# Self-attention pipeline of layer 1: splitting the rounding of the exponentials between the scalar and GpSimd engines, regrouping the scalar engine's query/key copies, and reordering the vector engine's remainder step

A Trainium2 kernel in raw Bass, reviewed for correctness before it was run.

## The reference

~~~python
import numpy as np
import jax
import jax.numpy as jnp
def _softmax(x, axis=-1):
    return jax.nn.softmax(x, axis=axis)
def _gelu(x):
    return jax.nn.gelu(x, approximate=True)
def _silu(x):
    return jax.nn.silu(x)
def _sigmoid(x):
    return jax.nn.sigmoid(x)
def _layernorm(x, axis=-1, eps=1e-05):
    m = jnp.mean(x, axis=axis, keepdims=True)
    v = jnp.var(x, axis=axis, keepdims=True)
    return (x - m) / jnp.sqrt(v + eps)
def _scatter_add(tgt, idx, src, axis=0):
    return tgt.at[idx].add(src)
def _segment_sum(src, seg, n):
    return jax.ops.segment_sum(src, seg, n)
kernel_name = 'mk_xattn_seq_d2_seqx_r4_da6764'
def setup_inputs(seed: int=0):
    np.random.seed(seed)
    _w = jnp.asarray
    def _rec_inputs():
        import jax
        import jax.numpy as jnp
        _rk = jax.random.key(seed)
        x = -0.0002928 + 1 * jax.random.normal(jax.random.fold_in(_rk, 1), (8, 512, 256), jnp.float32)
        _lenS = 512 - jax.random.randint(jax.random.fold_in(_rk, 7), (8,), 0, max(1, 512 // 4) + 1, jnp.int32)
        _lenS2 = 64 - jax.random.randint(jax.random.fold_in(_rk, 8), (8,), 0, max(1, 64 // 4) + 1, jnp.int32)
        _ctx_768P = jax.random.normal(jax.random.fold_in(_rk, 11), (8, 16, 192), jnp.float32)
        _ctx_768c = jax.random.dirichlet(jax.random.fold_in(_rk, 511), 0.3 * jnp.ones((16,), jnp.float32), (8, 64))
        _ctx_768t = jnp.einsum('bsk,bkd->bsd', _ctx_768c, _ctx_768P)
        _ctx_768t = _ctx_768t * jax.lax.rsqrt(jnp.mean(jnp.square(_ctx_768t)) + 1e-12) * 0.953939
        ctx_768 = 2.09791e-05 + 1.00001 * (_ctx_768t + 0.3 * jax.random.normal(jax.random.fold_in(_rk, 611), (8, 64, 192), jnp.float32))
        return (x, ctx_768)
    x, ctx_768 = _rec_inputs()
    def _L0_xattn_setup():
        import jax, jax.numpy as jnp
        import numpy as np
        DIM1, DIM2, H = (256, 192, 16)
        HID = 4 * DIM1
        EPS = 1e-05
        def layernorm(x, w, b):
            mu = jnp.mean(x, axis=-1, keepdims=True)
            var = jnp.mean((x - mu) ** 2, axis=-1, keepdims=True)
            return (x - mu) * jax.lax.rsqrt(var + EPS) * w + b
        key = jax.random.key(seed)
        ks = jax.random.split(key, 12)
        s1 = 1.0 / np.sqrt(DIM1)
        s2 = 1.0 / np.sqrt(DIM2)
        sh = 1.0 / np.sqrt(HID)
        return {'x': jax.random.normal(ks[0], (4, 256, DIM1), jnp.float32), 'y': jax.random.normal(ks[1], (4, 256, DIM2), jnp.float32), 'ln1_w': jnp.ones((DIM1,), jnp.float32), 'ln1_b': jnp.zeros((DIM1,), jnp.float32), 'ln2_w': jnp.ones((DIM2,), jnp.float32), 'ln2_b': jnp.zeros((DIM2,), jnp.float32), 'ln3_w': jnp.ones((DIM1,), jnp.float32), 'ln3_b': jnp.zeros((DIM1,), jnp.float32), 'Wq': jax.random.uniform(ks[2], (DIM1, DIM1), jnp.float32, -s1, s1), 'Wkv': jax.random.uniform(ks[3], (DIM2, 2 * DIM1), jnp.float32, -s2, s2), 'Wproj': jax.random.uniform(ks[4], (DIM1, DIM1), jnp.float32, -s1, s1), 'bproj': jnp.zeros((DIM1,), jnp.float32), 'W1': jax.random.uniform(ks[5], (DIM1, HID), jnp.float32, -s1, s1), 'b1': jnp.zeros((HID,), jnp.float32), 'W2': jax.random.uniform(ks[6], (HID, DIM1), jnp.float32, -sh, sh), 'b2': jnp.zeros((DIM1,), jnp.float32)}
    _L0_xattn_all = _L0_xattn_setup()
    _L0_xattn_in = {k: v for k, v in _L0_xattn_all.items() if k in ('ln1_w', 'ln1_b', 'ln2_w', 'ln2_b', 'ln3_w', 'ln3_b', 'Wq', 'Wkv', 'Wproj', 'bproj', 'W1', 'b1', 'W2', 'b2')}
    del _L0_xattn_all
    def _L1_xattn_setup():
        import jax, jax.numpy as jnp
        import numpy as np
        HEADS = 16
        D_HEAD = 64
        EPS = 1e-05
        def _ln(x, g, b):
            m = jnp.mean(x, axis=-1, keepdims=True)
            v = jnp.var(x, axis=-1, keepdims=True)
            return (x - m) * jax.lax.rsqrt(v + EPS) * g + b
        def _attn(xq, xc, Wq, Wk, Wv, Wo, bo):
            B, N, _ = xq.shape
            S = xc.shape[1]
            q = (xq @ Wq).reshape(B, N, HEADS, D_HEAD)
            k = (xc @ Wk).reshape(B, S, HEADS, D_HEAD)
            v = (xc @ Wv).reshape(B, S, HEADS, D_HEAD)
            scale = D_HEAD ** (-0.5)
            scores = jnp.einsum('bnhd,bshd->bhns', q, k) * scale
            attn = jax.nn.softmax(scores, axis=-1)
            out = jnp.einsum('bhns,bshd->bnhd', attn, v).reshape(B, N, HEADS * D_HEAD)
            return out @ Wo + bo
        def _geglu_ff(x, Wp, bp, Wf, bf):
            h = x @ Wp + bp
            a, gate = jnp.split(h, 2, axis=-1)
            return a * jax.nn.gelu(gate, approximate=False) @ Wf + bf
        key = jax.random.key(seed)
        ks = jax.random.split(key, 16)
        dim, ctx, inner, ffin = (256, 192, HEADS * D_HEAD, 4 * 256)
        def w(k, i, o):
            return jax.random.normal(k, (i, o), jnp.float32) * i ** (-0.5)
        inp = {'x': jax.random.normal(ks[0], (4, 512, dim), jnp.float32), 'context': jax.random.normal(ks[1], (4, 77, ctx), jnp.float32), 'Wq1': w(ks[2], dim, inner), 'Wk1': w(ks[3], dim, inner), 'Wv1': w(ks[4], dim, inner), 'Wo1': w(ks[5], inner, dim), 'bo1': jnp.zeros((dim,), jnp.float32), 'Wq2': w(ks[6], dim, inner), 'Wk2': w(ks[7], ctx, inner), 'Wv2': w(ks[8], ctx, inner), 'Wo2': w(ks[9], inner, dim), 'bo2': jnp.zeros((dim,), jnp.float32), 'Wp': w(ks[10], dim, 2 * ffin), 'bp': jnp.zeros((2 * ffin,), jnp.float32), 'Wf': w(ks[11], ffin, dim), 'bf': jnp.zeros((dim,), jnp.float32), 'g1': jnp.ones((dim,), jnp.float32), 'b1': jnp.zeros((dim,), jnp.float32), 'g2': jnp.ones((dim,), jnp.float32), 'b2': jnp.zeros((dim,), jnp.float32), 'g3': jnp.ones((dim,), jnp.float32), 'b3': jnp.zeros((dim,), jnp.float32)}
        return inp
    _L1_xattn_all = _L1_xattn_setup()
    _L1_xattn_in = {k: v for k, v in _L1_xattn_all.items() if k in ('Wq1', 'Wk1', 'Wv1', 'Wo1', 'bo1', 'Wq2', 'Wk2', 'Wv2', 'Wo2', 'bo2', 'Wp', 'bp', 'Wf', 'bf', 'g1', 'b1', 'g2', 'b2', 'g3', 'b3')}
    del _L1_xattn_all
    return {'x': x, 'ctx_768': ctx_768, 'L0_xattn_ln1_w': _L0_xattn_in['ln1_w'], 'L0_xattn_ln1_b': _L0_xattn_in['ln1_b'], 'L0_xattn_ln2_w': _L0_xattn_in['ln2_w'], 'L0_xattn_ln2_b': _L0_xattn_in['ln2_b'], 'L0_xattn_ln3_w': _L0_xattn_in['ln3_w'], 'L0_xattn_ln3_b': _L0_xattn_in['ln3_b'], 'L0_xattn_Wq': _L0_xattn_in['Wq'], 'L0_xattn_Wkv': _L0_xattn_in['Wkv'], 'L0_xattn_Wproj': _L0_xattn_in['Wproj'], 'L0_xattn_bproj': _L0_xattn_in['bproj'], 'L0_xattn_W1': _L0_xattn_in['W1'], 'L0_xattn_b1': _L0_xattn_in['b1'], 'L0_xattn_W2': _L0_xattn_in['W2'], 'L0_xattn_b2': _L0_xattn_in['b2'], 'L1_xattn_Wq1': _L1_xattn_in['Wq1'], 'L1_xattn_Wk1': _L1_xattn_in['Wk1'], 'L1_xattn_Wv1': _L1_xattn_in['Wv1'], 'L1_xattn_Wo1': _L1_xattn_in['Wo1'], 'L1_xattn_bo1': _L1_xattn_in['bo1'], 'L1_xattn_Wq2': _L1_xattn_in['Wq2'], 'L1_xattn_Wk2': _L1_xattn_in['Wk2'], 'L1_xattn_Wv2': _L1_xattn_in['Wv2'], 'L1_xattn_Wo2': _L1_xattn_in['Wo2'], 'L1_xattn_bo2': _L1_xattn_in['bo2'], 'L1_xattn_Wp': _L1_xattn_in['Wp'], 'L1_xattn_bp': _L1_xattn_in['bp'], 'L1_xattn_Wf': _L1_xattn_in['Wf'], 'L1_xattn_bf': _L1_xattn_in['bf'], 'L1_xattn_g1': _L1_xattn_in['g1'], 'L1_xattn_b1': _L1_xattn_in['b1'], 'L1_xattn_g2': _L1_xattn_in['g2'], 'L1_xattn_b2': _L1_xattn_in['b2'], 'L1_xattn_g3': _L1_xattn_in['g3'], 'L1_xattn_b3': _L1_xattn_in['b3']}
def reference(x, ctx_768, L0_xattn_ln1_w, L0_xattn_ln1_b, L0_xattn_ln2_w, L0_xattn_ln2_b, L0_xattn_ln3_w, L0_xattn_ln3_b, L0_xattn_Wq, L0_xattn_Wkv, L0_xattn_Wproj, L0_xattn_bproj, L0_xattn_W1, L0_xattn_b1, L0_xattn_W2, L0_xattn_b2, L1_xattn_Wq1, L1_xattn_Wk1, L1_xattn_Wv1, L1_xattn_Wo1, L1_xattn_bo1, L1_xattn_Wq2, L1_xattn_Wk2, L1_xattn_Wv2, L1_xattn_Wo2, L1_xattn_bo2, L1_xattn_Wp, L1_xattn_bp, L1_xattn_Wf, L1_xattn_bf, L1_xattn_g1, L1_xattn_b1, L1_xattn_g2, L1_xattn_b2, L1_xattn_g3, L1_xattn_b3):
    import jax
    import jax.numpy as jnp
    def _L0_xattn_ref(x, y, ln1_w, ln1_b, ln2_w, ln2_b, ln3_w, ln3_b, Wq, Wkv, Wproj, bproj, W1, b1, W2, b2):
        import jax, jax.numpy as jnp
        import numpy as np
        DIM1, DIM2, H = (256, 192, 16)
        HID = 4 * DIM1
        EPS = 1e-05
        def layernorm(x, w, b):
            mu = jnp.mean(x, axis=-1, keepdims=True)
            var = jnp.mean((x - mu) ** 2, axis=-1, keepdims=True)
            return (x - mu) * jax.lax.rsqrt(var + EPS) * w + b
        B, N1, C1 = x.shape
        hd = C1 // H
        scale = hd ** (-0.5)
        xn = layernorm(x, ln1_w, ln1_b)
        yn = layernorm(y, ln2_w, ln2_b)
        q = (xn @ Wq).reshape(B, N1, H, hd).transpose(0, 2, 1, 3)
        kv = (yn @ Wkv).reshape(B, y.shape[1], 2, H, hd)
        k = kv[:, :, 0].transpose(0, 2, 1, 3)
        v = kv[:, :, 1].transpose(0, 2, 1, 3)
        attn = jax.nn.softmax(jnp.einsum('bhqd,bhkd->bhqk', q, k) * scale, axis=-1)
        o = jnp.einsum('bhqk,bhkd->bhqd', attn, v).transpose(0, 2, 1, 3).reshape(B, N1, C1)
        x = x + (o @ Wproj + bproj)
        h = jax.nn.gelu(layernorm(x, ln3_w, ln3_b) @ W1 + b1, approximate=False)
        x = x + (h @ W2 + b2)
        return x
    def _L1_xattn_ref(x, context, Wq1, Wk1, Wv1, Wo1, bo1, Wq2, Wk2, Wv2, Wo2, bo2, Wp, bp, Wf, bf, g1, b1, g2, b2, g3, b3):
        import jax, jax.numpy as jnp
        import numpy as np
        HEADS = 16
        D_HEAD = 64
        EPS = 1e-05
        def _ln(x, g, b):
            m = jnp.mean(x, axis=-1, keepdims=True)
            v = jnp.var(x, axis=-1, keepdims=True)
            return (x - m) * jax.lax.rsqrt(v + EPS) * g + b
        def _attn(xq, xc, Wq, Wk, Wv, Wo, bo):
            B, N, _ = xq.shape
            S = xc.shape[1]
            q = (xq @ Wq).reshape(B, N, HEADS, D_HEAD)
            k = (xc @ Wk).reshape(B, S, HEADS, D_HEAD)
            v = (xc @ Wv).reshape(B, S, HEADS, D_HEAD)
            scale = D_HEAD ** (-0.5)
            scores = jnp.einsum('bnhd,bshd->bhns', q, k) * scale
            attn = jax.nn.softmax(scores, axis=-1)
            out = jnp.einsum('bhns,bshd->bnhd', attn, v).reshape(B, N, HEADS * D_HEAD)
            return out @ Wo + bo
        def _geglu_ff(x, Wp, bp, Wf, bf):
            h = x @ Wp + bp
            a, gate = jnp.split(h, 2, axis=-1)
            return a * jax.nn.gelu(gate, approximate=False) @ Wf + bf
        x = _attn(_ln(x, g1, b1), _ln(x, g1, b1), Wq1, Wk1, Wv1, Wo1, bo1) + x
        x = _attn(_ln(x, g2, b2), context, Wq2, Wk2, Wv2, Wo2, bo2) + x
        x = _geglu_ff(_ln(x, g3, b3), Wp, bp, Wf, bf) + x
        return x
    x = _L0_xattn_ref(x, ctx_768, L0_xattn_ln1_w, L0_xattn_ln1_b, L0_xattn_ln2_w, L0_xattn_ln2_b, L0_xattn_ln3_w, L0_xattn_ln3_b, L0_xattn_Wq, L0_xattn_Wkv, L0_xattn_Wproj, L0_xattn_bproj, L0_xattn_W1, L0_xattn_b1, L0_xattn_W2, L0_xattn_b2)
    x = _L1_xattn_ref(x, ctx_768, L1_xattn_Wq1, L1_xattn_Wk1, L1_xattn_Wv1, L1_xattn_Wo1, L1_xattn_bo1, L1_xattn_Wq2, L1_xattn_Wk2, L1_xattn_Wv2, L1_xattn_Wo2, L1_xattn_bo2, L1_xattn_Wp, L1_xattn_bp, L1_xattn_Wf, L1_xattn_bf, L1_xattn_g1, L1_xattn_b1, L1_xattn_g2, L1_xattn_b2, L1_xattn_g3, L1_xattn_b3)
    return x
_drawn_inputs = setup_inputs
def setup_inputs(seed=0):
    import zlib
    import numpy as np
    out = dict(_drawn_inputs(seed))
    spreads = {'L0_xattn_ln1_w': (1.0, 0.6),
     'L0_xattn_ln1_b': (0.0, 2.0),
     'L0_xattn_ln2_w': (1.0, 0.2),
     'L0_xattn_ln2_b': (0.0, 0.1),
     'L0_xattn_ln3_w': (1.0, 0.2),
     'L0_xattn_ln3_b': (0.0, 0.271),
     'L0_xattn_bproj': (0.0, 0.1),
     'L0_xattn_b1': (0.0, 0.1),
     'L0_xattn_b2': (0.0, 0.1),
     'L1_xattn_bo1': (0.0, 0.1),
     'L1_xattn_bo2': (0.0, 0.1),
     'L1_xattn_bp': (0.0, 0.1),
     'L1_xattn_bf': (0.0, 0.1),
     'L1_xattn_g1': (1.0, 0.2),
     'L1_xattn_b1': (0.0, 0.1),
     'L1_xattn_g2': (1.0, 0.2),
     'L1_xattn_b2': (0.0, 0.334),
     'L1_xattn_g3': (1.0, 0.2),
     'L1_xattn_b3': (0.0, 0.1)}
    factors = {}
    for name, (base, spread) in spreads.items():
        noise = np.random.default_rng([zlib.crc32(name.encode()), seed]).standard_normal(out[name].shape)
        drawn = base * np.exp(spread * noise) if base else spread * noise
        out[name] = jnp.asarray(drawn.astype(out[name].dtype))
    for name, factor in factors.items():
        out[name] = (out[name] * factor).astype(out[name].dtype)
    return out
~~~

## The kernel before

This version passed the check below.

Parts that the change does not touch are left out, as marked.

~~~python
import numpy as np
import concourse.bass as bass
from concourse import mybir
from concourse.alu_op_type import AluOpType as ALU
from contextlib import ExitStack
from dataclasses import dataclass
FP = mybir.dt.float32
FR = mybir.dt.float32r
ACT = mybir.ActivationFunctionType
AX = mybir.AxisListType
NB, NT, C, CC, NK, FF = 8, 512, 256, 192, 64, 1024
EPS = 1e-5
P_LN1W, P_LN1B, P_LN2W, P_LN2B, P_LN3W, P_LN3B = 0, 2, 4, 6, 8, 10
P_G1, P_B1, P_G2, P_B2, P_G3, P_B3 = 12, 14, 16, 18, 20, 22
P_FB1, P_FBP, NPAR = 24, 32, 48
K_ID, NCON = 0, 128
NR, NF, NALL = 20480, 3616, 29064
def constants():
    return np.eye(128, dtype=np.float32)
class Event:
    def __init__(self, sem, base, step):
        self.sem, self.base, self.step = sem, base, step
# ... lines 23 to 72 left out
def build(nc, x, ctx_in, par, con, bias, wts, out):
    es = ExitStack()
    with es:
        R = es.enter_context(nc.sbuf_tensor("R", [128, NR], FR))
        F = es.enter_context(nc.sbuf_tensor("F", [128, NF], FP))
        PS = es.enter_context(nc.psum_tensor("PS", [128, 4096], FP))
        xs = nc.dram_tensor("xs", [NB, NT, C], FP, kind="Internal").ap()
        sd = nc.dram_tensor("sd", [4, 4096], FP, kind="Internal").ap()
        gd = nc.dram_tensor("gd", [NB, 128, 8, 256], FP, kind="Internal").ap()
        vd = nc.dram_tensor("vd", [NB, 128, 8, 256], FP, kind="Internal").ap()
        gd2 = nc.dram_tensor("gd2", [2, 128, 8, 2, 256], FP, kind="Internal").ap()
        vd2 = nc.dram_tensor("vd2", [2, 128, 8, 2, 256], FP, kind="Internal").ap()
        sems, counts = {}, {}
        def event(name, count, step=1):
            if name not in sems:
                sems[name] = es.enter_context(nc.semaphore(name))
# ... lines 89 to 92 left out
        def steps(name):
            return Steps(es.enter_context(nc.semaphore(name)))
# ... lines 95 to 103 left out
        def transposes(o, v, k, n=128):
            for q in range(4):
                last = nc.tensor.transpose(o[0:n, 128 * q:128 * q + 128], v[:, q, 128 * k:128 * k + n], ident)
            return last
        def act_copy(o, i, **k):
            return nc.scalar.activation(o, i, ACT.Identity, **k)
        def pool_copy(o, i):
            return nc.gpsimd.tensor_scalar(o, i, 1.0, 1.0, ALU.mult, ALU.mult)
        def dve_rest(o, i, hi):
# ... lines 113 to 144 left out
        BUFS = {0: (0, 2, 3, 4, 1), 2: (1, 0), 3: (1, 2, 3, 4, 0)}
        BEFORE = {2: 0, 3: 2}
# ... lines 147 to 156 left out
        def xbuf(st, b):
            return XB[st][b % len(BUFS[st])]
        def sp_load(st, b, src):
            i = x_at(st, b)
            sp.wait_ge(x_out[i], store_no[st, b] - 1)
            if st:
                sp.wait_ge(x_out[x_at(BEFORE[st], b)], store_no[BEFORE[st], b])
            nc.sync.dma_start(xbuf(st, b), view(src, b)).then_inc(x_in[i].sem, 16)
        def sp_store(st, b, dst, added, n):
            sp.wait_ge(added, n)
            nc.sync.dma_start(view(dst, b), xbuf(st, b)).then_inc(x_out[x_at(st, b)].sem, 16)
        def sp_bias(i):
            sp.wait_ge(x_bias, 8 * i - 1)
            nc.sync.dma_start(brow, bias[i].partition_broadcast(128)).then_inc(bias_in.sem, 16)
        def ln_stats(src, n):
            dve.wait_ge(par_in, 1)
            for q in range(4):
# ... lines 174 to 184 left out
        def ln_pool_rstd(k):
# ... lines 186 to 188 left out
            nc.gpsimd.tensor_tensor(rstd, ve, mhalf, ALU.pow).then_inc(ln_rstd.sem, 1)
        def ln_scale(k, src, n):
            dve.wait_ge(ln_rstd, k)
            dve.wait_ge(ln_nl, k - 1)
# ... lines 193 to 195 left out
            m.then_inc(ln_unit.sem, 1)
        def ln_scale_act(k, src):
            act.wait_ge(ln_shift, k - 1)
            act.wait_ge(ln_nl, k - 1)
# ... lines 200 to 226 left out
        def ln_split_pool(k, to):
            pool.wait_ge(ln_aff, 2 * k + 1)
            pool_copy(to[0], xf).then_inc(ln_nh.sem, 1)
            pool.wait_ge(ln_nh, k)
            pool_rest(to[1], xf, to[0]).then_inc(ln_nl.sem, 1)
# ... lines 232 to 264 left out
        def sp_weight(jobs, i):
# ... lines 266 to 268 left out
            if before:
                sp.wait_ge(w_lo_pool if before[-1].by_pool else w_lo_dve, before[-1].rest)
            nc.sync.dma_start(jobs[i].stage, jobs[i].src).then_inc(w_in[jobs[i].port].sem, 16)
        def dve_weight(job):
            dve.wait_ge(w_in[job.port], job.load)
            nc.vector.tensor_copy(job.hi, job.stage).then_inc(w_hi.sem, 1)
            dve_weight_rest(job)
        def act_weight(job):
            act.wait_ge(w_in[job.port], job.load)
            act_copy(job.hi, job.stage).then_inc(w_hi.sem, 1)
        def dve_weight_rest(job):
            if not job.by_pool:
# ... lines 281 to 288 left out
        with nc.sbuf_tensor("Y", [128, 2048], FR) as y:
            yn = Area(y, 2048).pair(2, NT)
            with nc.sbuf_tensor("R0", [128, 6528], FR) as r, nc.sbuf_tensor("F0", [128, 6144], FP) as g:
# ... lines 292 to 294 left out
                with nc.sbuf_tensor("S0", [128, 4096], FP) as stage5_at:
                    stage5 = Area(stage5_at, 4096).take(4096)
                with nc.sbuf_tensor("S1", [128, 4096], FR) as split5:
                    gr5, vr5 = [[shaped(split5, 2048 * k + 1024 * i, (2, 2, 256)) for i in range(2)] for k in range(2)]
                cT = ns[1]
            with nc.sbuf_tensor("R1", [128, 18816], FR) as r, nc.sbuf_tensor("F1", [128, 8200], FP) as g:
                ra, fa = Area(r, 18816), Area(g, 8200)
                KT, Q1 = ra.take(2, 2, NT), ra.pair(2, NT)
                VB = [ra.take(1168) for _ in range(2)]
# ... lines 304 to 314 left out
        with nc.sbuf_tensor("R3", [128, 24576], FR) as r, nc.sbuf_tensor("F3", [128, NALL - 24576], FP) as g:
# ... lines 316 to 323 left out
            OA, OB = wk[:, 2048:2560], wk[:, 2560:3072]
# ... lines 325 to 327 left out
        with (nc.sbuf_tensor("R4", [128, p3_at], FR) as r, nc.sbuf_tensor("F4", [128, 6144], FP) as g,
              nc.sbuf_tensor("R5", [128, 4096], FR) as r2, nc.sbuf_tensor("F5", [128, 2048], FP) as g2,
              nc.sbuf_tensor("R6", [128, 2048], FR) as r3, nc.sbuf_tensor("F6", [128, NALL - p3_at - 14336], FP) as g3):
# ... lines 331 to 336 left out
            PT = ra.pair(8, 128)
# ... lines 338 to 343 left out
        XB = {0: X1, 2: [X0[1], X0[0]], 3: X4}
# ... lines 345 to 445 left out
        def act_products():
            for k, n in ((0, 128), (1, 64)):
                act.wait_ge(ctx_tr, k)
                act_copy(cT[0][0:n, k, :], bank(k)[0:n, :]).then_inc(ctx_hi.sem, 1)
            for job in g0[:4]:
                act_weight(job)
# ... lines 452 to 462 left out
            for s in range(9):
                p = s - 1
                if s < 8:
                    act.wait_ge(kt5_mm, s)
                    act.wait_ge(g5_mm, 2 * (s - 2) + 1)
                    act_copy(kt5[s % 2][0], bank(0)).then_inc(kt5_hi.sem, 1)
                    act.wait_ge(vt5_mm, s)
                    act.wait_ge(vw5_mm, 4 * (s - 2) + 3)
# ... lines 471 to 476 left out
                if p >= 0:
                    wait_weights(act, "k2", "q2", "v2", "o2")
                    act.wait_ge(g5_out[p % 2], p // 2 - 1)
                    act.wait_ge(g5_mm, 2 * p)
                    act_copy(g5_view(gs5[p % 2], 0), g5_bank(0)).then_inc(g5_act.sem, 1)
                    act_copy(g5_view(gr5[p % 2][:, :, 0, :], 0), g5_bank(0, 0, 2)).then_inc(g5_hi.sem, 1)
                    act.wait_ge(g5_mm, 2 * p + 1)
                    act_copy(g5_view(gr5[p % 2][:, :, 0, :], 1), g5_bank(1, 0, 2)).then_inc(g5_hi.sem, 1)
                    act.wait_ge(vw5_out[p % 2], p // 2 - 1)
                    for i in (0, 2):
                        act.wait_ge(vw5_mm, 4 * p + i)
                        act_copy(vs5[p % 2][:, 2 * i:2 * i + 2, :], vw5_bank(i)).then_inc(vw5_act.sem, 1)
                    act.wait_ge(vw5_mm, 4 * p + 3)
                    act_copy(vr5[p % 2][:, :, 0, :], vw5_bank(3)).then_inc(vw5_hi.sem, 1)
        def dve_products():
            cx = xt[:, :, 0:CC]
# ... lines 493 to 620 left out
        def pe_attention0():
# ... lines 622 to 655 left out
            def output(m_):
# ... lines 657 to 664 left out
                m.then_inc(av0_mm.sem, 1)
            def project(m_):
                pe.wait_ge(o0_lo, m_)
                wait_weights(pe, "proj")
# ... lines 669 to 740 left out
        def act_attention0():
            def query(b):
                for g in range(2):
                    act.wait_ge(q0_mm, 2 * b + g)
                    act.wait_ge(sc0_mm, 4 * b - 1)
                    act_copy(Q1[0][:, g, :], bank(g)).then_inc(q0_hi.sem, 1)
            def value(b):
                act.wait_ge(v0_mm, b)
                act.wait_ge(v0_zero, 0)
                act.wait_ge(av0_mm, 2 * b - 1)
                for a in range(2):
                    for g in range(2):
                        to, src = values_at(VB[0], a, g)
                        m = act_copy(to, src)
                m.then_inc(v0_hi.sem, 1)
            def turned(c, half):
                act.wait_ge(t0_mm, 2 * c + half)
                act.wait_ge(av0_mm, c // 2 - 1)
                act_copy(turned0_at(PT1[0], c, half), quarter(bank(turn_bank[half]))).then_inc(t0_hi.sem, 1)
            def gelus(n):
                m_ = n % 8
# ... lines 762 to 769 left out
            for g in range(2):
                act.wait_ge(kt_mm, g)
                act_copy(KT[:, 0, g, :], bank(4 + g)).then_inc(kt_hi.sem, 1)
            query(0)
            value(0)
            for i in loop0:
# ... lines 776 to 798 left out
                if i % 2 == 1 and ok((i - 3) // 2, 2 * NB):
                    m_ = (i - 3) // 2
                    act.wait_ge(av0_mm, m_)
                    act.wait_ge(o0_mm, m_ - 1)
                    act_copy(OT1[0], bank(3)).then_inc(o0_hi.sem, 1)
                if i % 4 == 2 and ok((i - 2) // 4, NB) and i > 2:
                    value((i - 2) // 4)
# ... lines 806 to 812 left out
        def dve_attention0():
# ... lines 814 to 819 left out
            def value(b):
                dve.wait_ge(v0_hi, b)
                for a in range(2):
                    for g in range(2):
                        to, src = values_at(VB[1], a, g)
                        m = dve_rest(to, src, values_at(VB[0], a, g)[0])
                m.then_inc(v0_lo.sem, 1)
            def turned(c, half):
# ... lines 828 to 838 left out
            def differences(c):
# ... lines 840 to 842 left out
                nc.vector.tensor_tensor(heads(E1[c % 3]), heads(bank(0, 2)), mx4.unsqueeze(2).to_broadcast([128, 16, 64]),
                                        ALU.subtract).then_inc(sc0_sub.sem, 1)
            def rests(n):
                dve.wait_ge(h_hi, n)
                dve_rest(h1[n % 3][1], hf1[n % 3], h1[n % 3][0]).then_inc(h_lo.sem, 1)
# ... lines 848 to 854 left out
            for i in loop0:
# ... lines 856 to 868 left out
                if ok(n - 2, NM):
                    rests(n - 2)
                if ok(i, N0):
                    largest(i)
# ... lines 873 to 880 left out
                if ok(n - 1, NM):
                    rests(n - 1)
                if i % 4 == 3 and ok(i // 4 + 1, NB):
                    query(i // 4 + 1)
# ... lines 885 to 906 left out
        def pool_attention0():
            def rounds(n):
                pool.wait_ge(gelu, n)
                pool.wait_ge(down_mm, n - 3)
                pool_copy(h1[n % 3][0], hf1[n % 3]).then_inc(h_hi.sem, 1)
            pool.wait_ge(kt5_mm, 7)
            nc.gpsimd.memset(f32(slot[3]), 0.0).then_inc(k0_zero.sem, 1)
# ... lines 914 to 953 left out
        def after_attention0(queue):
            queue.wait_ge(down_mm, NM - 1)
            queue.wait_ge(gelu, NM - 1)
            queue.wait_ge(w_lo_dve, [j.rest for j in g3 if not j.by_pool][-1])
            queue.wait_ge(w_lo_pool, [j.rest for j in g3 if j.by_pool][-1])
            queue.wait_ge(h_lo, NM - 1)
            for b in (6, 7):
                queue.wait_ge(x_out[x_at(0, b)], store_no[0, b])
        N3 = 8 * NB
        loop3 = range(-1, N3 + 4)
        W3q, W3k, W3v, W3o = place("q1"), place("k1"), place("v1"), place("o1")
        top, low = slice(0, 64), slice(64, 128)
        v3_set = event("v_set", 1)
        m3_set = event("m_set", 1)
        qk_mm, q3_hi, q3_lo = event("qk_mm", 2 * N3), event("q_hi", 2 * N3), event("q_lo", 2 * N3)
        k3_hi, k3_dup, k3_lo = event("k_hi", 2 * N3), event("k_set", 2 * N3), event("k_lo", 2 * N3)
        k3_clear, k3_zero = event("k_clear", 2), event("k_zero", 2)
        v3_mm, v3_hi, v3_lo = event("v_mm", N3), event("v_hi", N3), event("v_lo", N3)
        b3_mm, b3_max = event("b_mm", 4 * N3), event("b_max", 4 * N3)
        nm3_mm, nm3_neg = event("nm_mm", N3), event("nm_neg", N3)
        c3_mm, e3 = event("c_mm", 4 * N3), event("exp", 4 * N3)
        p3_hi, p3_lo = event("p_hi", 4 * N3), event("p_lo", 4 * N3)
        d3_mm, d3_sum, d3_out = event("d_mm", 4 * N3), event("d_sum", N3), event("d_out", N3)
        rec3, mul3, o3_hi, o3_lo = event("rec", N3), event("o_mul", N3), event("o_hi", N3), event("o_lo", N3)
        o3_mm, o3_add = event("o_mm", N3), event("x_add", N3)
        sum3 = [event(f"sum_in{i}", N3, 16) for i in range(2)]
        out3 = [event(f"rec_out{i}", N3 // 2, 16) for i in range(2)]
        in3 = [event(f"rec_in{i}", N3, 16) for i in range(2)]
        g_in, v_in = [[event(f"{n}_in{i}", NB // 2, 16) for i in range(2)] for n in ("g", "v")]
        g_hi, g_lo, vw_hi, vw_lo = [event(n, 2 * NB - 4) for n in ("g_hi", "g_lo", "vw_hi", "vw_lo")]
        def sp_keys(b):
            to = f32(g_b[b % 2]).rearrange("p a h k w -> p a h (k w)")
            if b < 2:
                nc.sync.dma_start(to, gd2[b]).then_inc(g_in[b].sem, 16)
            else:
                nc.sync.dma_start(to[:, :, 1, :], gd[b]).then_inc(g_in[b % 2].sem, 16)
        def sp_values(b):
            if b < 2:
                nc.sync.dma_start(f32(vw_b[b]), vd2[b]).then_inc(v_in[b].sem, 16)
            else:
# ... lines 994 to 1004 left out
        def act_keys(b, half):
            act.wait_ge(g_in[b % 2], b // 2)
            v = g_b[b % 2][:, 4 * half:4 * half + 4]
            act_copy(v[:, :, 0], f32(v)[:, :, 1]).then_inc(g_hi.sem, 1)
        def pool_keys(b, half):
            pool.wait_ge(g_hi, 2 * b - 4 + half)
            v = g_b[b % 2][:, 4 * half:4 * half + 4]
            pool_rest(v[:, :, 1], f32(v)[:, :, 1], v[:, :, 0]).then_inc(g_lo.sem, 1)
        def act_values(b, half):
            act.wait_ge(v_in[b % 2], b // 2)
            v = vw_b[b % 2][:, 4 * half:4 * half + 4]
            act_copy(v[:, :, 0], f32(v)[:, :, 1]).then_inc(vw_hi.sem, 1)
        def pool_values(b, half):
            pool.wait_ge(vw_hi, 2 * b - 4 + half)
# ... lines 1019 to 1029 left out
        def sp_attention1():
# ... lines 1031 to 1033 left out
            for s in loop3:
                d = s - 1
                b, p = divmod(max(s, 0), 8)
                for j in range(4):
# ... lines 1038 to 1058 left out
                    if at == 0:
                        sp.wait_ge(qk_mm, 2 * N3 - 1)
                        sp_keys(0)
                        sp.wait_ge(v3_mm, N3 - 1)
# ... lines 1063 to 1071 left out
        def pe_attention1():
            def scores(t, j, part):
                i = t % 2
                kk = slice(128 * j, 128 * j + 128)
                if part == 0:
                    pe.wait_ge(q3_hi, 2 * t + 1)
                    pe.wait_ge(q3_lo, 2 * t + 1)
                    pe.wait_ge(k3_dup, 2 * t + 1)
                    pe.wait_ge(k3_lo, 2 * t + 1)
                    pe.wait_ge(k3_clear, i)
                    pe.wait_ge(e3, 4 * t + j - 1)
                    for h in range(2):
                        nc.tensor.matmul(bank(h), ka[i][h][:, kk], qa[i][h], start=True, stop=False)
                else:
                    pe.wait_ge(nm3_neg, t)
                    for h in range(2):
                        m = nc.tensor.matmul(bank(h), kb[i][h][:, kk], qb[i][h], start=False, stop=True)
                    m.then_inc(c3_mm.sem, 1)
            def project(u, n):
                b, p = divmod(u, 8)
                pe.wait_ge(ln_nl, 17 + b)
# ... lines 1093 to 1096 left out
                for k in range(2):
                    m = mm3(bank(2 + n), [v[:, k, 128 * p:128 * p + 128] for v in (W3q, W3k)[n]],
                            [v[:, k, :] for v in ns[b % 2]], k == 0, k == 1)
                m.then_inc(qk_mm.sem, 1)
            def project_v(u):
                b, p = divmod(u - u % 2, 8)
# ... lines 1103 to 1110 left out
            def largest(u, q, b0):
                i = u % 2
                pe.wait_ge(q3_hi, 2 * u + 1)
                pe.wait_ge(q3_lo, 2 * u + 1)
                pe.wait_ge(k3_hi, 2 * u + 1)
                pe.wait_ge(k3_lo, 2 * u + 1)
                for h in range(2):
                    m = nc.tensor.matmul(bank(b0 + h), qa[i][h][:, 128 * q:128 * q + 128], ka[i][h], start=True, stop=True)
                m.then_inc(b3_mm.sem, 1)
            def values(d, j):
                pe.wait_ge(p3_lo, 4 * d + j)
                pe.wait_ge(v3_lo, 2 * (d // 2) + j // 2)
                if j == 0:
                    pe.wait_ge(d3_out, d - 1)
                vh, vl = v3_s[(d // 2) % 2]
                for h in range(2):
                    cs = slice(64 * h, 64 * h + 128)
                    m = mm3(bank(4 + h), (vh[:, j, d % 2, cs], vl[:, j, d % 2, cs]),
                            [v[:, j, NT * h:NT * h + NT] for v in P3], j == 0, j == 3)
                m.then_inc(d3_mm.sem, 1)
            def output(e, half, bk):
                pe.wait_ge(o3_lo, e)
# ... lines 1133 to 1140 left out
            for s in loop3:
# ... lines 1142 to 1144 left out
                for j in range(4):
                    if ok(t, N3):
                        scores(t, j, 0)
                    if ok(u, N3) and j == 0:
                        project(u, 0)
                    if ok(t, N3):
                        scores(t, j, 1)
                    if ok(d, N3) and j == 0:
                        values(d, j)
                    if ok(u, N3) and j == 0:
                        project(u, 1)
                    if ok(u, N3) and j == 1:
                        project_v(u)
# ... lines 1158 to 1180 left out
                            pe.wait_ge(b3_max, min(4 * u - 1, 4 * N3 - 1))
                            pe.wait_ge(o3_add, e - 2)
                            output(e, 1, out3_bank(e, 1))
                    if ok(u, N3) and j == 3:
                        pe.wait_ge(b3_max, 4 * u + 3)
                        transposes(bank(6), M3, 0).then_inc(nm3_mm.sem, 1)
                    if ok(u, N3) and j in (1, 2):
                        if j == 2:
                            pe.wait_ge(b3_max, 4 * u)
                        largest(u, 2 * j - 2, 2)
                    for _ in range(early4.get(tail3(s, j), 0)):
                        next(ahead)
                    if j == 2 and norm:
                        pe.wait_ge(b3_max, 4 * u + 1)
                        ln_transpose(18 + b, 6)
            for _ in ahead:
                pass
        def act_attention1():
            def project(u, n):
                i, src = u % 2, bank(2 + n)
                act.wait_ge(qk_mm, 2 * u + n)
                if n == 0:
                    act.wait_ge(c3_mm, 4 * (u - 2) + 3)
                    for h in range(2):
                        act_copy(qa[i][h][top, :], src[64 * h:64 * h + 64, :])
                        act_copy(qa[i][h][low, :], src[64 * h:64 * h + 64, :]).then_inc(q3_hi.sem, 1)
                else:
                    for h in range(2):
                        act_copy(ka[i][h][top, :], src[64 * h:64 * h + 64, :]).then_inc(k3_hi.sem, 1)
            def exponent(t, j):
                n = 4 * t + j
                act.wait_ge(c3_mm, n)
                act.wait_ge(p3_lo, n - 2)
                nc.scalar.activation(pst3[n % 2], bank(0, 2), ACT.Exp, scale=0.125).then_inc(e3.sem, 1)
            ahead = act_attention2()
            for s in loop3:
                t, u, d = s, s + 1, s - 1
                b, p = divmod(max(t, 0), 8)
                for j in range(4):
                    if ok(u, N3) and j == 0:
                        project(u, 0)
                    if ok(t, N3):
                        exponent(t, j)
                    if ok(u, N3) and j == 0:
                        project(u, 1)
                    if ok(u, N3) and j == 1:
                        g = u // 2
                        act.wait_ge(v3_mm, u)
                        act.wait_ge(d3_mm, 4 * (2 * g - 3) + 3)
                        act.wait_ge(v3_set, 0)
                        src = bank(6).rearrange("p (t a e) -> p t a e", t=2, a=2)
                        tt = slice(2 * (u % 2), 2 * (u % 2) + 2)
                        for c in range(2):
                            m = act_copy(v3_s[g % 2][0][:, tt, :, 128 * c:128 * c + 64], src[:, :, :, 64 * c:64 * c + 64])
                        m.then_inc(v3_hi.sem, 1)
                    if ok(d, N3) and j == 3:
                        act.wait_ge(d3_mm, 4 * d + 3)
                        act.wait_ge(sum3[(d - 1) % 2], 2 * ((d - 1) // 2) + 1)
                        wait_weights(act, "o1")
                        act_copy(OB[64:65, :], bank(4)[64:65, :])
                        act_copy(OB[0:1, :], bank(5)[0:1, :]).then_inc(d3_sum.sem, 1)
                        act.wait_ge(o3_lo, d - 1)
                        act_copy(OA[0:64, :], bank(4)[0:64, :])
                        act_copy(OA[64:128, :], bank(5)[64:128, :]).then_inc(d3_out.sem, 1)
                    if ok(u, N3) and j == 3:
                        act.wait_ge(nm3_mm, u)
                        act.wait_ge(c3_mm, 4 * (u - 2) + 3)
                        act.wait_ge(k3_clear, u % 2)
                        for h in range(2):
                            m = act_copy(qb[u % 2][h][64:65, :], bank(6)[64 * h:64 * h + 1, :], scale=-1.0)
                        m.then_inc(nm3_neg.sem, 1)
                    for _ in range(early4.get(tail3(s, j), 0)):
                        next(ahead)
                    if j == 2 and ok(t, N3) and p == 6:
# ... lines 1255 to 1257 left out
        def dve_attention1():
            def project(u, n):
                i, src = u % 2, bank(2 + n)
                for h in range(2):
                    hs = src[64 * h:64 * h + 64, :]
                    if n == 0:
                        dve.wait_ge(q3_hi, 2 * u + h)
                        nc.vector.tensor_tensor(qb[i][h][top, :], hs, f32(qa[i][h])[top, :], ALU.subtract
                                                ).then_inc(q3_lo.sem, 1)
                    else:
                        dve.wait_ge(k3_hi, 2 * u + h)
                        nc.vector.tensor_tensor(ka[i][h][low, :], hs, f32(ka[i][h])[top, :], ALU.subtract
                                                ).then_inc(k3_lo.sem, 1)
            def clear(i):
                for h in range(2):
                    nc.vector.memset(f32(qb[i][h])[low, :], 0.0)
                    m = nc.vector.memset(f32(kb[i][h])[low, :], 0.0)
                m.then_inc(k3_zero.sem, 1)
                dve.wait_ge(k3_zero, i)
                for h in range(2):
                    m = nc.vector.memset(f32(kb[i][h])[64:65, :], 1.0)
                m.then_inc(k3_clear.sem, 1)
            def rests(n):
                if 0 <= n < 4 * N3:
                    dve.wait_ge(p3_hi, n)
                    dve_rest(P3[1][:, n % 4, :], pst3[n % 2], P3[0][:, n % 4, :]).then_inc(p3_lo.sem, 1)
            def largest(u, q, b0):
                dve.wait_ge(b3_mm, 4 * u + q)
                dve.wait_ge(nm3_mm, u - 1)
                dve.wait_ge(m3_set, 0)
                nc.vector.tensor_reduce(M3[:, q, 0:128:64], bank(b0, 2).rearrange("p (a b) -> p a b", a=2),
                                        AX.X, ALU.max).then_inc(b3_max.sem, 1)
            ahead = dve_attention2()
            for s in loop3:
                t, u, d = s, s + 1, s - 1
                b, p = divmod(max(t, 0), 8)
                more = ok(t, N3)
                for j in range(4):
                    if ok(u, N3) and j == 0:
                        project(u, 0)
                    if ok(d - 1, N3) and j == 0:
                        k, i = (d - 1) % 2, (d - 1) // 2
                        dve.wait_ge(sum3[k], 2 * i + 1)
                        dve.wait_ge(out3[k], i - 1)
                        nc.vector.reciprocal(SR3[k], SQ3[k]).then_inc(rec3.sem, 1)
                    if j == 0:
                        rests(4 * s - 1)
                    if ok(u, N3) and j == 0:
                        project(u, 1)
                        if u < 2:
                            clear(u)
                    if ok(u, N3) and j == 1:
                        s_ = v3_s[(u // 2) % 2]
                        src = bank(6).rearrange("p (t a e) -> p t a e", t=2, a=2)
                        tt = slice(2 * (u % 2), 2 * (u % 2) + 2)
                        dve.wait_ge(v3_hi, u)
                        for c in range(2):
                            cs = slice(128 * c, 128 * c + 64)
                            m = dve_rest(s_[1][:, tt, :, cs], src[:, :, :, 64 * c:64 * c + 64], s_[0][:, tt, :, cs])
                        m.then_inc(v3_lo.sem, 1)
                    if ok(u, N3) and j >= 2:
                        largest(u, 2 * j - 3, 6)
                    if j > 0:
                        rests(4 * s + j - 1)
                    e = s - 2 if j == 3 else s - 3
                    if j % 2 == 1 and ok(e, N3) and e % 2 == 1:
                        half = int(j == 1)
                        xv = xbuf(2, e // 8)[:, 2 * half:2 * half + 2, :]
                        dve.wait_ge(o3_mm, e - 1 + half)
                        dve.wait_ge(x_bias, 16 + e // 8)
                        if e % 8 > 1:
                            dve.wait_ge(o3_add, e - 3 + half)
                        nc.vector.tensor_tensor(xv, bank(out3_bank(e, half)).rearrange("p (a c) -> p a c", a=2), xv, ALU.add
                                                ).then_inc(o3_add.sem, 1)
                    if ok(u, N3) and j in (1, 2):
                        largest(u, 2 * j - 2, 2)
                    if s == 0:
                        for job in g4[2 * j:2 * j + 2]:
                            dve_weight(job)
                    for _ in range(early4.get(tail3(s, j), 0)):
                        next(ahead)
                    if more and j == 0 and p == 4:
                        ln_x_stats(*after3(b))
                if more and p == 4:
                    ln_scale(18 + b, xbuf(*after3(b)), C)
            for _ in ahead:
                pass
        def pool_attention1():
            nc.gpsimd.memset(M3, 0.0).then_inc(m3_set.sem, 1)
            for i in range(2):
                nc.gpsimd.memset(f32(v3_s[i][0][:, :, :, 64:128]), 1.0)
                m = nc.gpsimd.memset(f32(v3_s[i][1][:, :, :, 64:128]), 0.0)
            m.then_inc(v3_set.sem, 1)
            ahead = pool_attention2()
            for s in loop3:
                t, u, d = s, s + 1, s - 1
                b, p = divmod(max(t, 0), 8)
                more = ok(t, N3)
                for j in range(4):
                    if ok(u, N3) and j == 0:
                        for h in range(2):
                            pool.wait_ge(k3_hi, 2 * u + h)
                            pool_copy(kb[u % 2][h][top, :], f32(ka[u % 2][h])[top, :]).then_inc(k3_dup.sem, 1)
                    if ok(d - 1, N3) and j == 2:
                        f = d - 1
                        pool.wait_ge(in3[f % 2], 2 * (f // 2) + 1)
                        pool.wait_ge(d3_out, f)
                        nc.gpsimd.tensor_tensor(OA, OA, RS3, ALU.mult).then_inc(mul3.sem, 1)
                        pool.wait_ge(mul3, f)
                        pool.wait_ge(o3_mm, 2 * ((f - 2) // 2) + 1)
                        pool_copy(o3_s[f % 2][0], OA).then_inc(o3_hi.sem, 1)
                        pool.wait_ge(o3_hi, f)
                        pool_rest(o3_s[f % 2][1], OA, o3_s[f % 2][0]).then_inc(o3_lo.sem, 1)
                    if ok(t, N3):
                        pool.wait_ge(e3, 4 * t + j)
                        pool.wait_ge(d3_mm, 4 * (t - 1) + j)
                        pool_copy(P3[0][:, j, :], pst3[j % 2]).then_inc(p3_hi.sem, 1)
                    if s == 0:
                        for job in g4[2 * j:2 * j + 2]:
                            pool_weight(job)
                    for _ in range(early4_pool.get(tail3(s, j), 0)):
                        next(ahead)
                    if j == 2 and more and p == 6:
                        pool.wait_ge(v3_mm, 8 * (b - 1) + 7)
                        ln_split_pool(18 + b, ns[(b + 1) % 2])
                    if more and j == 0 and p == 4:
                        ln_pool_rstd(18 + b)
                if more and p == 4:
                    ln_add(pool, *after3(b))
            for _ in ahead:
                pass
        N4, LAG = 4 * NB, 8
        loop4 = range(N4 + LAG + 1)
        sc_mm, sc_max, sc_sub = event("sc_mm", N4), event("sc_max", N4), event("sc_sub", N4)
        e4, s4, rec4, p4_mul = event("exp", N4), event("sum", N4), event("rec", N4), event("p_mul", N4)
# ... lines 1393 to 1398 left out
        for i in loop4:
            kind = "x" if i % 4 == 0 and i > 0 or i == 2 else "g" if i % 4 == 2 and i >= 6 else None
            b = i // 4 + 1 if kind == "x" else (i - 6) // 4
            if kind and b < NB:
# ... lines 1403 to 1415 left out
        def sp_attention2():
            sp.wait_ge(d3_mm, 4 * N3 - 1)
            sp_load(3, 1, xs)
            sp_keys(1)
            for i in loop4:
                b = i // 4
                if i == 2:
                    sp.wait_ge(p3_lo, 4 * N3 - 1)
                    for k in range(4):
                        sp_weight(g5, k)
# ... lines 1426 to 1447 left out
        def pe_attention2():
# ... lines 1449 to 1457 left out
            def scores(c):
# ... lines 1459 to 1462 left out
                if c == 0:
                    pe.wait_ge(e3, 4 * N3 - 1)
                if c - 1 in norm4 and c - 1 >= LAG:
                    pe.wait_ge(ln_aff, 2 * norm4[c - 1][2] + 1)
# ... lines 1467 to 1504 left out
            for i in loop4:
# ... lines 1506 to 1512 left out
                if ok(i, N4):
                    scores(i)
                if ok(c, N4) and not beside(c):
                    turn(c, 1)
                if ok(n, NM):
# ... lines 1518 to 1531 left out
        def act_attention2():
            def turned(c, half):
                act.wait_ge(t4_mm, 2 * c + half)
                act.wait_ge(o4_mm, c - 1)
                act_copy(flat(PT[0][:, 4 * half:4 * half + 4, :]), turn4_bank(c, half)).then_inc(t4_hi.sem, 1)
            def gelus(n):
                m_ = n % 8
                act.wait_ge(up4_mm, 2 * n)
                act.wait_ge(gate4, n - 2)
                act.wait_ge(w_lo_pool, [j.rest for j in g5 if j.by_pool][-1])
                act.wait_ge(w_lo_dve, [j.rest for j in g5 if not j.by_pool][-1])
                nc.scalar.activation(gf4[n % 2], bank(5), ACT.Gelu, bias=prm[:, P_FBP + 8 + m_:P_FBP + 9 + m_]
                                     ).then_inc(gelu4.sem, 1)
            for i in loop4:
                c, n = i - 2, 2 * (i - LAG)
                if i == 2:
                    act.wait_ge(d3_mm, 4 * N3 - 1)
                if ok(c, N4):
                    turned(c, 0)
# ... lines 1551 to 1566 left out
        def dve_attention2():
# ... lines 1568 to 1582 left out
            def differences(c):
                dve.wait_ge(sc_max, c)
                if c == 0:
                    dve.wait_ge(d3_mm, 4 * N3 - 1)
                dve.wait_ge(t4_mm, 2 * (c - 3) + 1)
                nc.vector.tensor_tensor(heads(E4[c % 3]), heads(bank(0, 2)), mx4.unsqueeze(2).to_broadcast([128, 16, 64]),
                                        ALU.subtract).then_inc(sc_sub.sem, 1)
            def gates(n):
# ... lines 1591 to 1594 left out
                nc.vector.scalar_tensor_tensor(out=hf4[n % 2], in0=bank(4), scalar=prm[:, P_FBP + m_:P_FBP + m_ + 1],
                                               in1=gf4[n % 2], op0=ALU.add, op1=ALU.mult).then_inc(gate4.sem, 1)
            def rests(n):
                dve.wait_ge(h4_hi, n)
                dve_rest(h4[n % 2][1], hf4[n % 2], h4[n % 2][0]).then_inc(h4_lo.sem, 1)
            for i in loop4:
# ... lines 1601 to 1605 left out
                if ok(n - 1, NM):
                    rests(n - 1)
                if ok(i - 1, N4):
                    sums(i - 1)
                if ok(i, N4):
                    largest(i)
                if ok(c, N4) and not beside(c):
                    turned(c, 1)
                if ok(i, N4):
# ... lines 1615 to 1648 left out
        def pool_attention2():
            def rounds(n):
                pool.wait_ge(gate4, n)
                pool.wait_ge(down4_mm, n - 2)
                pool_copy(h4[n % 2][0], hf4[n % 2]).then_inc(h4_hi.sem, 1)
            for i in loop4:
                n = 2 * (i - LAG)
                if i == 2:
                    pool.wait_ge(qk_mm, 2 * N3 - 1)
                    pool.wait_ge(v3_mm, N3 - 1)
                if i == 6:
# ... lines 1660 to 1721 left out
_W = {"kv": "L0_xattn_Wkv", "q": "L0_xattn_Wq", "proj": "L0_xattn_Wproj", "w1": "L0_xattn_W1",
# ... lines 1723 to 1725 left out
_COLS = ["L0_xattn_ln1_w", "L0_xattn_ln1_b", "L0_xattn_ln2_w", "L0_xattn_ln2_b", "L0_xattn_ln3_w",
         "L0_xattn_ln3_b", "L1_xattn_g1", "L1_xattn_b1", "L1_xattn_g2", "L1_xattn_b2", "L1_xattn_g3",
         "L1_xattn_b3", "L0_xattn_b1", "L1_xattn_bp"]
_ROWS = ["L0_xattn_bproj", "L0_xattn_b2", "L1_xattn_bo1", "L1_xattn_bo2", "L1_xattn_bf"]
# ... lines 1730 to 1734 left out
def kernel(**inputs):
# ... lines 1736 to 1745 left out
    t = {k: nc.dram_tensor("in_" + k, v.shape, mybir.dt.from_np(v.dtype), kind="ExternalInput").ap()
         for k, v in arrays.items()}
    out = nc.dram_tensor("out_0", (NB, NT, C), FP, kind="ExternalOutput").ap()
# ... lines 1749 to 1752 left out
~~~

## The change

The change takes load off the GpSimd engine in the layer 1 self-attention loop. Of the four key tiles per head pair, the scalar engine now rounds the exponentials of tiles 1 and 2, and GpSimd keeps tiles 0 and 3, each engine with its own semaphore. The query copies are split by head so that the first exponent starts between the two halves. On the vector engine the residual add at `j == 3` now comes before the remainder subtraction, so the PSUM bank it reads is released sooner.

~~~diff
--- before.py
+++ after.py
@@ -971,9 +971,9 @@
         v3_mm, v3_hi, v3_lo = event("v_mm", N3), event("v_hi", N3), event("v_lo", N3)
         b3_mm, b3_max = event("b_mm", 4 * N3), event("b_max", 4 * N3)
         nm3_mm, nm3_neg = event("nm_mm", N3), event("nm_neg", N3)
         c3_mm, e3 = event("c_mm", 4 * N3), event("exp", 4 * N3)
-        p3_hi, p3_lo = event("p_hi", 4 * N3), event("p_lo", 4 * N3)
+        p3_act, p3_pool, p3_lo = event("p_act", 2 * N3), event("p_pool", 2 * N3), event("p_lo", 4 * N3)
         d3_mm, d3_sum, d3_out = event("d_mm", 4 * N3), event("d_sum", N3), event("d_out", N3)
         rec3, mul3, o3_hi, o3_lo = event("rec", N3), event("o_mul", N3), event("o_hi", N3), event("o_lo", N3)
         o3_mm, o3_add = event("o_mm", N3), event("x_add", N3)
         sum3 = [event(f"sum_in{i}", N3, 16) for i in range(2)]
@@ -1195,19 +1195,22 @@
                         ln_transpose(18 + b, 6)
             for _ in ahead:
                 pass
         def act_attention1():
-            def project(u, n):
-                i, src = u % 2, bank(2 + n)
-                act.wait_ge(qk_mm, 2 * u + n)
-                if n == 0:
-                    act.wait_ge(c3_mm, 4 * (u - 2) + 3)
-                    for h in range(2):
-                        act_copy(qa[i][h][top, :], src[64 * h:64 * h + 64, :])
-                        act_copy(qa[i][h][low, :], src[64 * h:64 * h + 64, :]).then_inc(q3_hi.sem, 1)
-                else:
-                    for h in range(2):
-                        act_copy(ka[i][h][top, :], src[64 * h:64 * h + 64, :]).then_inc(k3_hi.sem, 1)
+            def project_q(u, h):
+                i, src = u % 2, bank(2)
+                act.wait_ge(qk_mm, 2 * u)
+                act.wait_ge(c3_mm, 4 * (u - 2) + 3)
+                act_copy(qa[i][h][top, :], src[64 * h:64 * h + 64, :])
+                act_copy(qa[i][h][low, :], src[64 * h:64 * h + 64, :]).then_inc(q3_hi.sem, 1)
+            def project_k(u):
+                act.wait_ge(qk_mm, 2 * u + 1)
+                for h in range(2):
+                    act_copy(ka[u % 2][h][top, :], bank(3)[64 * h:64 * h + 64, :]).then_inc(k3_hi.sem, 1)
+            def rounded(t, j):
+                act.wait_ge(e3, 4 * t + j)
+                act.wait_ge(d3_mm, 4 * (t - 1) + j)
+                act_copy(P3[0][:, j, :], pst3[j % 2]).then_inc(p3_act.sem, 1)
             def exponent(t, j):
                 n = 4 * t + j
                 act.wait_ge(c3_mm, n)
                 act.wait_ge(p3_lo, n - 2)
@@ -1217,13 +1220,14 @@
                 t, u, d = s, s + 1, s - 1
                 b, p = divmod(max(t, 0), 8)
                 for j in range(4):
                     if ok(u, N3) and j == 0:
-                        project(u, 0)
+                        project_q(u, 0)
                     if ok(t, N3):
                         exponent(t, j)
                     if ok(u, N3) and j == 0:
-                        project(u, 1)
+                        project_q(u, 1)
+                        project_k(u)
                     if ok(u, N3) and j == 1:
                         g = u // 2
                         act.wait_ge(v3_mm, u)
                         act.wait_ge(d3_mm, 4 * (2 * g - 3) + 3)
@@ -1232,8 +1236,10 @@
                         tt = slice(2 * (u % 2), 2 * (u % 2) + 2)
                         for c in range(2):
                             m = act_copy(v3_s[g % 2][0][:, tt, :, 128 * c:128 * c + 64], src[:, :, :, 64 * c:64 * c + 64])
                         m.then_inc(v3_hi.sem, 1)
+                    if ok(t, N3) and j in (1, 2):
+                        rounded(t, j)
                     if ok(d, N3) and j == 3:
                         act.wait_ge(d3_mm, 4 * d + 3)
                         act.wait_ge(sum3[(d - 1) % 2], 2 * ((d - 1) // 2) + 1)
                         wait_weights(act, "o1")
@@ -1278,9 +1284,12 @@
                     m = nc.vector.memset(f32(kb[i][h])[64:65, :], 1.0)
                 m.then_inc(k3_clear.sem, 1)
             def rests(n):
                 if 0 <= n < 4 * N3:
-                    dve.wait_ge(p3_hi, n)
+                    if n % 4 in (1, 2):
+                        dve.wait_ge(p3_act, 2 * (n // 4) + n % 4 - 1)
+                    else:
+                        dve.wait_ge(p3_pool, 2 * (n // 4) + n % 4 // 3)
                     dve_rest(P3[1][:, n % 4, :], pst3[n % 2], P3[0][:, n % 4, :]).then_inc(p3_lo.sem, 1)
             def largest(u, q, b0):
                 dve.wait_ge(b3_mm, 4 * u + q)
                 dve.wait_ge(nm3_mm, u - 1)
@@ -1316,11 +1325,11 @@
                             m = dve_rest(s_[1][:, tt, :, cs], src[:, :, :, 64 * c:64 * c + 64], s_[0][:, tt, :, cs])
                         m.then_inc(v3_lo.sem, 1)
                     if ok(u, N3) and j >= 2:
                         largest(u, 2 * j - 3, 6)
-                    if j > 0:
+                    e = s - 2 if j == 3 else s - 3
+                    if j in (1, 2) or j == 3 and not (ok(e, N3) and e % 2 == 1):
                         rests(4 * s + j - 1)
-                    e = s - 2 if j == 3 else s - 3
                     if j % 2 == 1 and ok(e, N3) and e % 2 == 1:
                         half = int(j == 1)
                         xv = xbuf(2, e // 8)[:, 2 * half:2 * half + 2, :]
                         dve.wait_ge(o3_mm, e - 1 + half)
@@ -1328,8 +1337,10 @@
                         if e % 8 > 1:
                             dve.wait_ge(o3_add, e - 3 + half)
                         nc.vector.tensor_tensor(xv, bank(out3_bank(e, half)).rearrange("p (a c) -> p a c", a=2), xv, ALU.add
                                                 ).then_inc(o3_add.sem, 1)
+                        if j == 3:
+                            rests(4 * s + 2)
                     if ok(u, N3) and j in (1, 2):
                         largest(u, 2 * j - 2, 2)
                     if s == 0:
                         for job in g4[2 * j:2 * j + 2]:
@@ -1367,12 +1378,12 @@
                         pool.wait_ge(o3_mm, 2 * ((f - 2) // 2) + 1)
                         pool_copy(o3_s[f % 2][0], OA).then_inc(o3_hi.sem, 1)
                         pool.wait_ge(o3_hi, f)
                         pool_rest(o3_s[f % 2][1], OA, o3_s[f % 2][0]).then_inc(o3_lo.sem, 1)
-                    if ok(t, N3):
+                    if ok(t, N3) and j in (0, 3):
                         pool.wait_ge(e3, 4 * t + j)
                         pool.wait_ge(d3_mm, 4 * (t - 1) + j)
-                        pool_copy(P3[0][:, j, :], pst3[j % 2]).then_inc(p3_hi.sem, 1)
+                        pool_copy(P3[0][:, j, :], pst3[j % 2]).then_inc(p3_pool.sem, 1)
                     if s == 0:
                         for job in g4[2 * j:2 * j + 2]:
                             pool_weight(job)
                     for _ in range(early4_pool.get(tail3(s, j), 0)):
~~~

## The check

The check is the build for the chip, then a run in the instruction-level simulator with its race detector on. The run must end, and the outputs must be finite and agree with the reference within bounds. The ways it can end:

A. it passes
B. a data race: two accesses to the same memory (SBUF, PSUM or DRAM) that nothing orders, a PSUM bank conflict among them
C. a semaphore race: a wait that different increments can meet, or an increment or clear that is not ordered with a wait and can change what the wait sees
D. deadlock or hang: instructions wait on each other for ever, whether the build finds the cycle, the simulator stops, or the run times out
E. NaN or inf turns up in an output or on the way
F. wrong values: finite, but they differ from the reference by more than the check allows
G. a read of memory that was never written or still holds another tile's data, or an access out of bounds
H. the build refuses the kernel: no space, an operand or instruction that the hardware rules do not allow, or a check of the builder such as low-precision accumulation
I. the chip stops the program with an error

## The review, before the run

**Semaphore counts.** `p_hi` had one producer. It is replaced by `p_act`, incremented only by ACT, and `p_pool`, incremented only by Pool, so no wait can be met by two engines' increments.
- `rounded(t, j)` runs for `j in (1, 2)` over N3 = 64 trips, giving 128 increments against `2 * N3`. Pool's `j in (0, 3)` also gives 128.
- For n = 4t+1 and 4t+2, `2 * (n // 4) + n % 4 - 1` gives 2t and 2t+1.
- For n = 4t and 4t+3, `n % 4 // 3` gives 0 and 1, hence 2t and 2t+1. All match the producers' order.

**Remainder calls.** Step s calls `rests` on 4s, 4s+1 and 4s+2, and 4s+3 follows at `j == 0` of s+1. At `j == 3` the guard `not (ok(e, N3) and e % 2 == 1)` is the exact complement of the block holding the second call. Each n therefore runs once and in order, and `p3_lo` keeps its meaning.

**`pst3` (two buffers).** ACT writes it in `exponent`. ACT or Pool reads it to round, and DVE reads it in `rests`. Refill waits on `p3_lo, n - 2`, and that DVE step waited for the rounding, so both readers have finished. ACT's read of its own output is guarded by `act.wait_ge(e3, 4 * t + j)`.

**`P3[0]`.** Slots are disjoint by `j`, and each slot keeps one writer engine. Reuse waits on `d3_mm, 4 * (t - 1) + j`. PE's `values` waited on `p3_lo`, so the earlier DVE read is covered too. At t = 0 the write follows `exponent`, hence `c3_mm`, hence work that comes after the previous phase.

**Query and key buffers.** `project_q` keeps `c3_mm, 4 * (u - 2) + 3` for both heads. `project_k` inherits it by ACT program order. `q3_hi` still counts head 0, then head 1. Bank 2 is now read later by ACT, but PE's `largest` still waits for `q3_hi, 2 * u + 1` and `q3_lo` before overwriting it. ACT and DVE may overlap in bank 2 only on partition halves 0–63 and 64–127, as before; the Trainium skill's PSUM page puts collisions per bank and 32-partition quadrant.

**Deadlock, the main risk.**
- DVE `project(u, 0)` for head 1 now needs ACT past `exponent(t, 0)`. That exponent needs `p3_lo` 4t-2, which DVE produced at `j == 3` of the previous step, and PE `scores(t, 0)`. Neither needs the current DVE step.
- `exponent(t, 2)` now sits behind `rounded(t, 1)`, which needs PE `values(d, 1)`. That needs `p3_lo` 4d+1 from the previous step. A cycle would require PE to issue `values(d, 1)` after `scores(t, 3, 0)`. The placement for `j > 0` is in omitted lines, but the index and the visible order imply the same `j`.
- At `j == 3`, DVE adds before `rests(4 * s + 2)`. The add needs PE `output(e, 0)`, then Pool's `o3_lo` for s-2, produced at Pool `j == 2` from `d3_out` of the previous step and the reciprocal DVE computed at `j == 0`. The next consumers of `p3_lo` 4s+2 are `exponent(t+1, 0)` and `values(t, 2)`, both in step s+1. There is no cycle.
- In the tail, ACT's `next(ahead)` still follows the work of its own `j`. PE already could not wait across an exponent, so the new waits close no loop.

**Lost transitive order.** DVE no longer learns of Pool's `j == 2` output block through `p_hi`. Its visible users have their own waits, `o3_lo` in ACT and PE; DVE's users of Pool's other work have theirs, `ln_nl` in `ln_scale` and `x_bias` in the add. Pool's `ln_split_pool` waits on `v3_mm` and `ln_aff` itself.

**Numerics and build.** `act_copy` from SBUF fp32 into an FR tile is already used by `act_keys`. The low part subtracts whatever was rounded, so a different rounder is harmless. The added semaphore is at most a small step against the 256 on the core, of which some are reserved. No visible user of `p3_hi` remains.

Least trust: the omitted PE lines that place `values(d, j)` and `output`, together with the Pool tail overlap.

Chances: A 88%, B 4%, C 1%, D 4%, E 0.5%, F 1%, G 0.5%, H 0.8%, I 0.2%.

Forecast: A

## The result

The version passed the check. It also gave the right result on a Trainium2 chip.

## Why

The change moves half of one producer's work to another engine and reorders two in-order queues. No earlier attempt and no run with a part left out is shown, so the reasons below rest on the code and on the pass.

**The split semaphore.** `rounded(t, j)` runs for `j in (1, 2)` in each of the 64 trips with `ok(t, N3)`, so `p_act` receives 128 increments. Pool's `j in (0, 3)` gives `p_pool` 128.
- For n = 4t+1 and 4t+2, DVE's `2 * (n // 4) + n % 4 - 1` is 2t and 2t+1.
- For n = 4t and 4t+3, `2 * (n // 4) + n % 4 // 3` is also 2t and 2t+1.

One semaphore shared by both engines would have counted tiles without naming them. An ACT increment for tile 1 could then have met a wait meant for Pool's tile 0, since `exponent(t, 1)` waits for `p3_lo` at 4t-1 and not for tile 0 (not run). Without the `- 1`, the last ACT wait would have asked for index 128 when the last is 127 (not run).

**`pst3` and `P3[0]`.** ACT now reads its own output, and `act.wait_ge(e3, 4 * t + j)` orders that read. Queue order alone should not be relied on, since same-engine reads after writes can be stale.

`act.wait_ge(d3_mm, 4 * (t - 1) + j)` keeps the copy from overwriting a tile that PE's `values` still reads. The refill of `pst3[n % 2]` waits for `p3_lo, n - 2`. DVE increments `p3_lo` only after its wait on the rounding, so that one wait covers both readers.

**The split query copy.** On ACT, in code order, `project_q(u, 0)` comes first, then `exponent(t, 0)`, then `project_q(u, 1)` and `project_k(u)`, and then `exponent(t, 1)` at the next `j`. On DVE, `project(u, 0)` comes before `rests(4 * s - 1)`.

DVE therefore waits for ACT's second query half, and `exponent(t, 1)` waits for the `p3_lo` increment of index 4t-1 from that `rests`. The order works because the second half precedes `exponent(t, 1)`. Placed after that exponent, it would have made each engine wait for the other (not run).

`project_k` has no `c3_mm` wait of its own. It and Pool's copy into `kb`, which follows `k3_hi`, inherit that wait because `project_q` precedes `project_k` on ACT's queue.

**The rounding in ACT's queue.** `rounded(t, 1)` stands before `exponent(t, 2)`, so that exponent now also waits for PE's `values(d, 1)`. PE's `scores(t, 3, 0)` in turn waits for `e3` at index 4t+2. `values(d, 1)` must therefore come before `scores(t, 3, 0)` in PE's queue.

Before the change the wait on the rounding carried that dependence first to `exponent(t, 3)`, through `p3_lo`. The earlier pass therefore did not settle the tighter order. The PE call is in omitted lines, and the run's end shows that the order holds.

**The add before `rests(4 * s + 2)`.** The visible users of that remainder are `exponent(t+1, 0)` and `values(t, 2)`, both for the next step. The add needs PE's output for e = s-2, whose factor Pool finishes at `j == 2`. The visible parts of that chain do not use the delayed remainder. The guard at `j == 3` is the complement of the block with the second call, so no `rests` is skipped or repeated.

The evidence does not show how much slack these orders have, nor how the phase tail interleaves in the omitted lines.

## On a chip

In general a simulator pass leaves engine timing open: by the Trainium skill's page "PSUM — Partial Sum Buffer", a collision on one bank and quadrant depends on real overlap, and near the edge of the overlap it can give wrong reads even without an error. Here a trn2 run also gave the right result. That result shows the values of that run and does not prove order under every timing.

## The review in hindsight

The forecast was right. The deciding steps were the counter arithmetic (2t and 2t+1 on both semaphores, 128 increments each) and the remark that the `pst3` refill waits on `p3_lo`, which already follows both readers. It also rightly named the PE placement of `values(d, j)` among its least certain points.

For the split query copy, the review followed DVE's wait through `exponent(t, 0)` to index 4t-2 and PE's `scores(t, 0)`, which was right. The wait in the other direction, which it did not spell out, is that of `exponent(t, 1)`, which needs `p3_lo` at index 4t-1 from a DVE step queued behind `project(u, 0)`. The diff shows it is safe, because `project_q(u, 1)` is called at `j == 0`.

The sentence "PE already could not wait across an exponent, so the new waits close no loop" was asserted, not derived. The new ACT wait does tighten PE's order by one exponent relative to the earlier version. The conclusion was correct, but that sentence does not carry it.

## What to carry to other kernels

When one producer's work is divided between two engines and an increment of one could meet a wait meant for the other, give each engine its own semaphore and recompute every consumer index from the tile number through the last trip. When a wait is added in the middle of an in-order queue, list what now stands behind it and check that the producer of the awaited value does not need any of that. A pass of the earlier version does not vouch for the tighter order. Check also which operations had no wait of their own and relied on an earlier instruction in the same queue.
